# A change to a kernel

A Trainium2 kernel in raw Bass. Each change is traced through the code before it is run; then its result is given, and at the end why.

## The kernel

This version passes the check below. Parts that the changes do not touch are left out, as marked.

~~~python
from contextlib import ExitStack
import concourse.bass as bass
from concourse import mybir
F32 = mybir.dt.float32
BF16 = mybir.dt.bfloat16
I32 = mybir.dt.int32
U32 = mybir.dt.uint32
ALU = mybir.AluOpType
ACT = mybir.ActivationFunctionType
AX = mybir.AxisListType.X
P = 128
EPS = 1e-5
NEG = -1.0e38
class Chain:
    def __init__(self, eng, sem):
        self.eng, self.sem, self.n = eng, sem, 0
    def link(self, ins):
        self.n += 1
        ins.then_inc(self.sem, 1)
        self.eng.wait_ge(self.sem, self.n)
def build(nc, x_in, rms1_w, rms2_w, in_proj_w, conv_w, conv_b, x_proj_w, dt_proj_w, dt_proj_b,
          A_log, D_skip, out_proj_w, router_w, Wg, Wu, Wd, W_dq, W_uq, W_dkv, W_uk, W_uv, W_o,
          w_gate, w_up, w_down, out):
    NB, L, D = x_in.shape
    NT = NB * L // P
    TB = L // P
    DI = in_proj_w.shape[1] // 2
    CT = DI // P
    NS = A_log.shape[1]
# ... lines 30 to 36 left out
    NH, HS = 16, D // 16
    HG = 4
    HB = 2
    HL = HB * L
    QS = float(HS) ** -0.5
# ... lines 42 to 46 left out
    with ctx:
        def sb(name, shape, dt=F32):
            return ctx.enter_context(nc.sbuf_tensor(name, shape, dt))
        def sem(name):
            return ctx.enter_context(nc.semaphore(name))
        ps = ctx.enter_context(nc.psum_tensor("ps", [P, 8, 512], F32))
        def bank(k, n=1):
            return ps[:, k, :] if n == 1 else ps[:, k:k + n, :]
# ... lines 55 to 57 left out
        xT = sb("xT", [P, 2, L])
        stats = sb("stats", [P, NT, 6])
        mv = sb("mv", [P, NT, 2])
        small = sb("small", [P, 4, NT])
        ident = sb("ident", [P, P])
        cmask = sb("cmask", [P, L])
        identb = sb("identb", [P, P], BF16)
        kmask = sb("kmask", [P, P], BF16)
        neghalf = sb("neghalf", [P, NT])
        moew = sb("moew", [P, 2, 3, FF])
# ... lines 68 to 78 stand in the diff
        wtok = sb("wtok", [P, NT, NE])
        iota8 = sb("iota8", [P, NE])
        wqq = sb("wqq", [P, D])
        junk_r = sb("junk_r", [P, 2 * TB])
# ... lines 83 to 89 stand in the diff
            n = 1
            for s in shape:
                n *= s
            words = n if dt != BF16 else n // 2
            a = arena[:, at[0]:at[0] + words]
            at[0] += words
            assert at[0] <= ARENA, at[0]
            if dt != F32:
                a = a.bitcast(dt)
            names = " ".join(f"a{i}" for i in range(len(shape)))
            if len(shape) == 1:
                return a
            return a.rearrange(f"p ({names}) -> p {names}", **{f"a{i}": s for i, s in enumerate(shape)})
# ... lines 103 to 114 left out
        sel = carve([2 * NS, P], BF16)
# ... lines 116 to 124 left out
        bc3 = carve([HL], BF16)
# ... lines 126 to 131 left out
        at[0] = scan_from
        bs = carve([2, HL])
# ... lines 134 to 140 stand in the diff
        wflt = carve([3, HID])
        adq, auq, adkv, auk, auv, ao = (carve([P]) for _ in range(6))
# ... lines 143 to 145 left out
        hh = carve([2, FT, L])
        at[0] = 0
# ... lines 148 to 160 stand in the diff
        s_x = [sem(f"x_loaded{b}") for b in range(NB)]
        s_w = sem("mamba_weights_loaded")
# ... lines 163 to 171 left out
        s_wpc = sem("weight_prep_copied")
# ... lines 173 to 183 left out
        s_dts = sem("dt_ready")
        s_bc3 = sem("bc_split_ready")
# ... lines 186 to 191 stand in the diff
        s_dl = sem("delta_ready")
        s_dx = sem("dx_ready")
        s_bps = sem("b_broadcast_done")
        s_cps = sem("c_broadcast_done")
        s_bs = sem("b_copied")
# ... lines 197 to 199 left out
        s_hc = sem("hC_ready")
        s_ys = sem("y_summed")
# ... lines 202 to 226 left out
        s_fd = sem("ffn_down_done")
        s_fa = sem("ffn_added")
# ... lines 229 to 244 stand in the diff
        s_ot = sem("o_copied")
        s_ott = sem("o_transposed")
        s_ya = sem("attn_added")
        block = ctx.enter_context(nc.Block())
        def wait(eng, s, n):
            if not isinstance(n, int) or n > 0:
# ... lines 251 to 256 stand in the diff
                 (w2c[:, :], rms2_w.rearrange("(p o) -> p o", o=1)),
                 (ipw[:, :], in_proj_w), (dtw[0:RK, :], dt_proj_w), (rw[:, :], router_w),
# ... lines 259 to 261 left out
        for e in range(CT):
            rows = x_proj_w[e * P:e * P + P, :]
# ... lines 264 to 267 left out
        def turn(rows, cols=P):
# ... lines 269 to 272 left out
        for src, dst in ((0, wgT), (1, wuT), (2, None)):
# ... lines 274 to 278 left out
        prep += [(turn(QL), auq[:, 0:QL], ident[:], True, auqT[0:QL, :], 0),
                 (turn(P), ao[:, :], ident[:], True, aoT[:, :], 0),
                 (turn(P), adq[0:QL, :], auqT[0:QL, :], False, wqq[:], n0 + 1),
                 (turn(P), auqT[0:QL, :], adq[0:QL, :], False, aqqT[:, :], n0 + 1),
                 (turn(KVL), auk[:, 0:KVL], aqqT[:, :], False, akT[0:KVL, :], n0 + 4),
                 (turn(KVL), auv[:, 0:KVL], aoT[:, :], False, av[0:KVL, :], n0 + 2),
# ... lines 285 to 295 stand in the diff
            sp.sem_inc(s_acc, 2)
            for b in range(NB):
                sp.dma_start(x[:, tiles(b), :], xd[b]).then_inc(s_x[b], 16)
            for dst, src in (
# ... lines 300 to 304 left out
            ):
                sp.dma_start(dst, src).then_inc(s_aw, 16)
            with sp.Fori(0, NE // 2) as pair:
                e0 = pair * 2
                for k in range(2):
                    sp.wait_ge(s_dn, e0 * 4 + 4 * (k + 1))
                    e = e0 + k
                    for i, w in enumerate((Wg, Wu)):
                        sp.dma_start(moew[:, k, i, :],
# ... lines 314 to 319 stand in the diff
            sp.wait_ge(s_out, 16 * NB)
        @block.gpsimd
        def _(pool):
            G = nc.gpsimd
            ch = Chain(pool, s_pch)
            G.memset(ident[:], 0.0)
# ... lines 326 to 333 stand in the diff
            G.affine_select(out=cmask[:, L - P:L], in_=cmask[:, L - P:L], compare_op=ALU.is_ge, fill=NEG,
                            base=0, pattern=[[-1, P]], channel_multiplier=1)
            G.affine_select(out=kmask[:], in_=kmask[:], compare_op=ALU.is_ge, fill=NEG,
                            base=0, pattern=[[1, P]], channel_multiplier=-1)
            G.iota(iota8[:], pattern=[[1, NE]], base=0, channel_multiplier=0,
                   allow_small_or_imprecise_dtypes=True)
# ... lines 340 to 357 stand in the diff
                G.tensor_tensor(small[:, 2, col:col + width], small[:, src, col:col + width],
                                neghalf[:, col:col + width], ALU.pow).then_inc(s_rstd, 1)
            for h in range(HB):
                for c in range(HB):
                    b = HB * h + c
                    powers(5 * h + 2 * c + 1, TB * b, TB)
                    powers(5 * h + 2 * c + 2, TB * b, TB)
                for c in range(HB):
                    pool.wait_ge(s_dl, HB * h + c + 1)
                    G.tensor_tensor(dx[:, :, c * L:c * L + L], delta[:, :, c * L:c * L + L],
                                    xc[:, :, c * L:c * L + L], ALU.mult).then_inc(s_dx, 1)
                pool.wait_ge(s_dx, HB * h + HB)
                with pool.Fori(0, NS // 2) as pair:
                    n0 = pair * 2
                    for k in range(2):
                        n = n0 + (h * NS + k)
                        pool.wait_ge(s_bs, n + 1)
                        for e in range(CT):
                            pool.wait_ge(s_scan, 2 * n + e + 1)
# ... lines 377 to 385 stand in the diff
            ch = Chain(act, s_ach)
            for dst, src in loads:
                act.dma_start(dst, src).then_inc(s_w, 16)
            S.preload_act_table(ACT.Exp)
            act.wait_ge(s_w, 16 * len(loads))
            S.activation(aneg[:, :, :], aneg[:, :, :], ACT.Exp).then_inc(s_aexp, 1)
            act.wait_ge(s_aw, 16 * 9)
            S.copy(wflt[:, :, :], wint[:, :, :]).then_inc(s_wflt, 1)
            for h in range(HB):
                for c in range(HB):
                    b = HB * h + c
                    act.wait_ge(s_tr, b + 1)
                    S.activation(xT[:, c, :], bank(c), ACT.Copy, scale=w1c[:, 0:1]).then_inc(s_xT, 1)
                for c in range(HB):
                    b = HB * h + c
                    banks = ((2, 3, 4, 5), (6, 7, 0, 1))[c]
                    for e in range(CT):
                        act.wait_ge(s_ip, 4 * b + e + 1)
                        S.copy(xip[:, c, e, 4:4 + L], bank(banks[e])).then_inc(s_xi, 1)
                    for e in range(CT):
                        act.wait_ge(s_ip, 4 * b + 2 + e + 1)
                        S.activation(zs[:, e, c * L:c * L + L], bank(banks[2 + e]), ACT.Silu).then_inc(s_zs, 1)
                for c in range(HB):
                    b = HB * h + c
                    for e in range(CT):
                        act.wait_ge(s_cv, 2 * b + e + 1)
                        S.activation(xc[:, e, c * L:c * L + L], bank((2, 6)[c] + e), ACT.Silu,
                                     bias=convb[:, e:e + 1]).then_inc(s_xc, 1)
# ... lines 414 to 437 left out
                for c in range(HB):
                    b = HB * h + c
                    act.wait_ge(s_tr2, b + 1)
                    S.activation(h2T[:, b, :], bank(6 + c), ACT.Copy, scale=w2c[:, 0:1]).then_inc(s_h2T, 1)
                act.wait_ge(s_rx, h + 1)
                S.activation(small_r(h), small_r(h), ACT.Exp).then_inc(s_re, 1)
            act.wait_ge(s_wt, HB)
            S.preload_act_table(ACT.Silu)
            with act.Fori(0, NE // 2) as pair:
                e0 = pair * 2
                for j in range(2 * NB):
                    for f in range(FT):
# ... lines 450 to 452 left out
                        S.activation(sg[:, f % 2, :], bank(f % 2), ACT.Silu).then_inc(s_sg, 1)
            def ffn(p):
                for b in range(NB):
                    q = p * NB + b
                    act.wait_ge(s_ft, q + 1)
                    S.copy(xT[:, b % 2, :], bank(6 + b % 2)).then_inc(s_fxT, 1)
                    for f in range(HT):
                        m = q * HT + f
                        act.wait_ge(s_fg, m + 1)
                        wait(act, s_fh, m - 1)
                        S.activation(fsg[:, m % 2, :], bank(m % 2), ACT.Silu, scale=DQ).then_inc(s_fs, 1)
            ffn(0)
# ... lines 465 to 504 stand in the diff
            V = nc.vector
            ch = Chain(dve, s_dch)
            count = {"var": 0}
            def moments(src, b, n=TB):
# ... lines 509 to 515 left out
            def power(n):
                count["var"] += 1
                n.then_inc(s_var, 1)
                dve.wait_ge(s_rstd, count["var"])
# ... lines 520 to 527 left out
            V.tensor_copy(identb[:], ident[:])
            V.tensor_copy(sel[:, :, :], selr[:, :].unsqueeze(2).to_broadcast([P, 2 * NS, P]))
            for e in range(CT):
                for k in range(DC):
                    V.tensor_scalar(convd[:, e, k, :], ident[:], convw[:, e, k:k + 1], None, ALU.mult)
                last = V.tensor_scalar(dskd[:, e, :], ident[:], dsk[:, e:e + 1], None, ALU.mult)
# ... lines 534 to 549 stand in the diff
                    sl = slice(TB * b, TB * b + TB)
                    dve.wait_ge(s_x[b], 16)
                    moments(x, b)
                    power(V.tensor_scalar(small[:, 1, sl], mv[:, sl, 1], EPS, None, ALU.add))
# ... lines 554 to 566 left out
                for c in range(HB):
                    b = HB * h + c
                    cs = slice(c * L, c * L + L)
                    src = ps[0:96, (5, 1)[c], :]
# ... lines 571 to 577 left out
                for c in range(HB):
# ... lines 579 to 583 left out
                    V.scalar_tensor_tensor(u[:, c, :, :], v[:, c, :, :], -1.0, v[:, c, :, :],
                                           ALU.mult, ALU.min).then_inc(s_v, 1)
                for c in range(HB):
                    b = HB * h + c
                    dve.wait_ge(s_u, b + 1)
                    V.scalar_tensor_tensor(delta[:, :, c * L:c * L + L], v[:, c, :, :], 0.0, u[:, c, :, :],
                                           ALU.max, ALU.add).then_inc(s_dl, 1)
# ... lines 591 to 594 left out
                with dve.Fori(0, NS // 2) as pair:
                    n0 = pair * 2
                    for k in range(2):
                        n = n0 + (h * NS + k)
                        for e in range(CT):
                            dve.wait_ge(s_da, 2 * n + e + 1)
                            dve.wait_ge(s_dbx, 2 * n + e + 5)
                            dve.wait_ge(s_hc, 2 * n + e + 1)
                            V.tensor_tensor_scan(hst[:, e, :], dA[:, k, e, :], dBx[:, k, e, :], 0.0,
                                                 ALU.mult, ALU.add).then_inc(s_scan, 1)
                        dve.wait_ge(s_cps, n + 1)
# ... lines 606 to 616 stand in the diff
                    b = HB * h + c
                    dve.wait_ge(s_op, b + 1)
                    V.tensor_tensor(r[:, tiles(b), :], bank(4 + c).rearrange("p (j d) -> p j d", j=TB),
                                    r[:, tiles(b), :], ALU.add).then_inc(s_r, 1)
                dve.wait_ge(s_r, HB * h + HB)
                sl = slice(2 * TB * h, 2 * TB * h + 2 * TB)
# ... lines 623 to 637 left out
                V.tensor_tensor(sc, lg, m8.unsqueeze(2).to_broadcast([P, NTH, NE]), ALU.subtract).then_inc(s_rx, 1)
# ... lines 639 to 655 left out
            with dve.Fori(0, NE // 2) as pair:
# ... lines 657 to 664 left out
                def add(j):
# ... lines 666 to 680 left out
            def layernorm(b, k, done):
                sl = slice(TB * b, TB * b + TB)
# ... lines 683 to 688 left out
            def ffn(p):
                def head(b):
                    if p == 0:
                        ch.link(V.tensor_tensor(x[:, tiles(b), :], x[:, tiles(b), :], r[:, tiles(b), :], ALU.add))
                    else:
                        dve.wait_ge(s_ya, TB * (b + 1))
                    wait(dve, s_ft, p * NB + b - 1)
                    layernorm(b, b % 2, s_fn)
                def hid(b, f):
# ... lines 698 to 700 left out
                    if f == 0:
                        wait(dve, s_fd, p * NB + b - 1)
                    V.tensor_tensor(fhh[:, b % 2, f, :], fsg[:, m % 2, :], bank(2 + m % 2), ALU.mult).then_inc(s_fh, 1)
                def add(b):
                    q = p * NB + b
                    dve.wait_ge(s_fd, q + 1)
                    V.scalar_tensor_tensor(x[:, tiles(b), :], bank(4 + b % 2).rearrange("p (j d) -> p j d", j=TB),
                                           DQ * DQ, x[:, tiles(b), :], ALU.mult, ALU.add).then_inc(s_fa, 1)
                head(0)
                for b in range(NB):
                    if b + 1 < NB:
                        head(b + 1)
                    for f in range(HT):
                        hid(b, f)
                        if f == 1 and b:
                            add(b - 1)
# ... lines 717 to 766 stand in the diff
            T = nc.tensor
            def mm(o, l, rr, start=True, stop=True):
                return T.matmul(o, l, rr, start=start, stop=stop)
            pe.wait_ge(s_const, 2)
            pe.wait_ge(s_wflt, 1)
            pe.wait_ge(s_aw, 16 * 9)
# ... lines 773 to 779 stand in the diff
                    pe.wait_ge(s_rx, h)
                for c in range(HB):
                    b = HB * h + c
                    pe.wait_ge(s_nb, b + 1)
                    for j in range(TB):
                        last = T.transpose(ps[:, c, j * P:j * P + P], nb[:, c, j, :], ident[:])
                    last.then_inc(s_tr, 1)
                pe.wait_ge(s_xT, HB * h + HB)
                for c in range(HB):
                    banks = ((2, 3, 4, 5), (6, 7, 0, 1))[c]
                    for m in range(4):
                        mm(bank(banks[m]), ipw[:, m * P:m * P + P], xT[:, c, :]).then_inc(s_ip, 1)
# ... lines 792 to 812 left out
                for c in range(HB):
                    b = HB * h + c
                    pe.wait_ge(s_dts, b + 1)
                    for e in range(CT):
                        mm(bank((2, 6)[c] + e), dtw[0:RK, e * P:e * P + P], dts[0:RK, c, :]).then_inc(s_dtp, 1)
                pe.wait_ge(s_v, HB * h + HB)
                pe.wait_ge(s_bc3, HB * h + HB)
# ... lines 820 to 853 stand in the diff
                        for e in range(CT):
                            last = mm(ps[:, 4 + c, j * P:j * P + P], zs[:, e, c * L + j * P:c * L + j * P + P],
# ... lines 856 to 897 left out
            def ffn(p):
# ... lines 899 to 905 left out
                def gate_up(b, f):
                    m = (p * NB + b) * HT + f
                    wait(pe, s_fh, m - 1)
                    mm(bank(m % 2), wgT[:, f * P:f * P + P], xT[:, b % 2, :]).then_inc(s_fg, 1)
                    mm(bank(2 + m % 2), wuT[:, f * P:f * P + P], xT[:, b % 2, :]).then_inc(s_fu, 1)
                def down(b):
                    q = p * NB + b
                    pe.wait_ge(s_fh, q * HT + HT)
                    wait(pe, s_fa, q - 1)
# ... lines 915 to 927 left out
                            down(b - 1)
# ... lines 929 to 1017 stand in the diff
_INS = ["L0_attn_a_" + n for n in _INS] + ["L0_attn_b_" + n for n in
# ... lines 1019 to 1021 left out
def kernel(**inputs):
# ... lines 1023 to 1027 left out
    arrays, args = {}, []
    for name in _INS:
        a = _np.ascontiguousarray(inputs[name])
        arrays[f"in_{name}"] = a
        args.append(nc.dram_tensor(f"in_{name}", a.shape, _mybir.dt.from_np(a.dtype), kind="ExternalInput").ap())
# ... lines 1033 to 1036 left out
~~~

## The check

Each version is built for the chip and then run in the instruction-level simulator with its race detector on. The run must end, and the outputs must be finite and agree with the reference within bounds. A version can fail by a data race, a semaphore race, a deadlock, NaN or inf, wrong values, a read of memory that it has not written, or a refusal by the build. The simulator fills memory that was never written with NaN and refuses most reads of bytes that still belong to an earlier tile.

## Change 1, to the kernel above

~~~diff
--- before.py
+++ after.py
@@ -68,11 +68,8 @@
         wgT = sb("wgT", [P, HID])
         wuT = sb("wuT", [P, HID])
         wdT = sb("wdT", [P, HT, D])
-        wqm = sb("wqm", [P, HG, D])
         mT = sb("mT", [P, D])
         vx = sb("vx", [P, D])
-        hmask = sb("hmask", [P, HG])
-        hone = sb("hone", [P, HG])
         w1c = sb("w1c", [P, 1])
         w2c = sb("w2c", [P, 1])
         rw = sb("rw", [P, NE])
@@ -83,7 +80,7 @@
         rmax = sb("rmax", [P, 2 * TB, 8])
         ridx = sb("ridx", [P, 2 * TB, 8], U32)
         req = sb("req", [P, 2, 2 * TB, NE])
-        ARENA = 35 * 1024
+        ARENA = 38 * 1024
         arena = sb("arena", [P, ARENA])
         at = [0]
         def carve(shape, dt=F32):
@@ -134,7 +131,7 @@
         dA = carve([2, CT, HL])
         dBx = carve([2, CT, HL])
         hst = carve([CT, HL])
-        hC = carve([CT, HL])
+        hC = carve([2, CT, HL])
         assert v_to <= at[0]
         at[0] = scan_from
         wint = carve([3, HID], I32)
@@ -148,13 +145,20 @@
         fsg = carve([2, L])
         fhh = carve([2, HT, L])
         at[0] = 0
-        qm = carve([HG, L])
-        qa = carve([2, HG, L])
-        km = carve([2, HG, L])
-        vv = carve([2, TB, NH, 32])
-        pt = carve([2, HG, L])
-        ot = carve([HG, L])
-        zm = carve([TB, HG, P])
+        QR = 7 * HS
+        MR = QR + 3
+        qq = carve([NB, NH // 2, L], BF16)
+        kk = carve([NB, NH // 2, L], BF16)
+        vv = carve([NB, TB, NH, 32])
+        pt = carve([2, 4, L])
+        ot = carve([4, L])
+        qp = carve([2, 3, L], BF16)
+        qr = carve([2, L])
+        nm = carve([2, TB, 2, NH // 2])
+        nr = carve([2, TB, 2, NH // 2])
+        m3 = carve([2, TB, 2, 3, NH // 2], BF16)
+        mrow = carve([2, L], BF16)
+        onesr = carve([NH // 2, L], BF16)
         junk = carve([2, L])
         rs = carve([TB, NH])
         yn = carve([TB, D])
@@ -186,6 +190,8 @@
         s_dtp = sem("dt_proj_done")
         s_v = sem("softplus_input_ready")
         s_aexp = sem("exp_A_ready")
+        s_ones = sem("ones_placed")
+        s_vv1 = sem("values_cleared")
         s_vv0 = sem("attn_buffers_cleared")
         s_rs = sem("reciprocal_sum_ready")
         s_u = sem("softplus_log_ready")
@@ -229,16 +235,19 @@
         s_an = sem("attn_normalised")
         s_at = sem("attn_transposed")
         s_axT = sem("attn_xT_ready")
-        s_aq = sem("attn_q_done")
-        s_ak = sem("attn_k_done")
+        s_aq = sem("attn_qk_done")
         s_av = sem("attn_v_done")
-        s_qm = sem("q_masked")
-        s_km = sem("k_masked")
+        s_qh = sem("first_part_ready")
+        s_qr = sem("rest_ready")
+        s_qp = sem("parts_ready")
+        s_qk = [sem(f"qk_rows_placed{b}") for b in range(NB)]
         s_vv = sem("v_ready")
         s_s1 = sem("scores_q_major")
         s_mx = sem("row_max_ready")
-        s_zq = sem("q_with_max_done")
-        s_qa = sem("q_with_max_ready")
+        s_m3 = sem("max_parts_ready")
+        s_mt = sem("max_transposed")
+        s_mr = sem("max_rows_ready")
+        s_mp = [sem(f"max_rows_placed{b}") for b in range(NB)]
         s_s2 = sem("scores_k_major")
         s_ex = sem("exp_done")
         s_pv = sem("pv_done")
@@ -251,6 +260,7 @@
                 eng.wait_ge(s, n)
         def tiles(b):
             return slice(TB * b, TB * b + TB)
+        max_rows = bank(7).bitcast(BF16)[0:3 * NH, 0:L]
         def small_r(h):
             return wtok[:, 2 * TB * h:2 * TB * h + 2 * TB, :]
         loads = [(w1c[:, :], rms1_w.rearrange("(p o) -> p o", o=1)),
@@ -285,11 +295,30 @@
                  (turn(P), adkv[0:KVL, :], akT[0:KVL, :], False, mT[:], n0 + 5),
                  (turn(P), adkv[0:KVL, :], av[0:KVL, :], False, vx[:], n0 + 6)]
         NPREP = len(prep)
+        PAIRS, UNITS, LAG = NH // 2, (NH // 4) * TB, 2
+        steps = [("project", 0), ("project", 1)]
+        for a in range(NB * PAIRS + PAIRS + LAG):
+            b, j = divmod(a, PAIRS)
+            if b < NB:
+                steps.append(("maxima", b, j))
+                if j == PAIRS - 1:
+                    steps.append(("place_max", b))
+                if j == 3 and b + 2 < NB:
+                    steps.append(("project", b + 2))
+            for c in (2 * (a - PAIRS - LAG), 2 * (a - PAIRS - LAG) + 1):
+                if 0 <= c < NB * UNITS:
+                    steps.append(("unit", c))
+                    if c % UNITS == UNITS - 1:
+                        steps.append(("finish", c // UNITS))
+        def attend(**parts):
+            for name, *args in steps:
+                if name in parts:
+                    parts[name](*args)
         @block.sync
         def _(sp):
             sp.sem_inc(s_dbx, 4)
             sp.sem_inc(s_scan, 4)
-            sp.sem_inc(s_ys, 2)
+            sp.sem_inc(s_ys, 4)
             sp.sem_inc(s_hc, 2)
             sp.sem_inc(s_hm, 2)
             sp.sem_inc(s_dn, 8)
@@ -314,6 +343,23 @@
                                      w[bass.ds(e, 1), :, :].rearrange("e p f -> (e p) f")).then_inc(s_mw[k], 16)
                     sp.dma_start(moew[:, k, 2, :].rearrange("p (t d) -> p t d", t=FT),
                                  Wd[bass.ds(e, 1), :, :].rearrange("e (t p) d -> p (e t) d", p=P)).then_inc(s_mw[k], 16)
+            sp.wait_ge(s_vv0, 2)
+            for b in range(NB):
+                for r in range(2):
+                    sp.dma_start(kk[64 * r + QR:64 * r + MR, b, :, :], onesr[0:3, :, :]).then_inc(s_ones, 16)
+            def project(b):
+                for w, (dst, parts) in enumerate(((qq, (0, 0, 1, 0, 2, 1, 1)), (kk, (0, 1, 0, 2, 0, 1, 2)))):
+                    sp.wait_ge(s_qp, 2 * (2 * b + w) + 2)
+                    for n, part in enumerate(parts):
+                        for r in range(2):
+                            sp.dma_start(dst[64 * r + HS * n:64 * r + HS * n + HS, b, :, :],
+                                         qp[64 * r:64 * r + 64, w, part, :]).then_inc(s_qk[b], 16)
+            def place_max(b):
+                sp.wait_ge(s_mr, b + 1)
+                for r in range(2):
+                    sp.dma_start(qq[64 * r + QR:64 * r + MR, b, :, :],
+                                 mrow[3 * PAIRS * r:3 * PAIRS * (r + 1), b % 2, :]).then_inc(s_mp[b], 16)
+            attend(project=project, place_max=place_max)
             for b in range(NB):
                 sp.wait_ge(s_fa, NB + b + 1)
                 sp.dma_start(od[b], x[:, tiles(b), :]).then_inc(s_out, 16)
@@ -326,8 +372,6 @@
             G.memset(selr[:, :], 0.0)
             G.memset(cmask[:], 0.0)
             G.memset(kmask[:], 0.0)
-            G.memset(hmask[:], 0.0)
-            G.memset(hone[:], 0.0)
             ch.link(G.memset(neghalf[:], -0.5))
             G.affine_select(out=ident[:], in_=ident[:], compare_op=ALU.not_equal, fill=1.0, base=0,
                             pattern=[[-1, P]], channel_multiplier=1).then_inc(s_const, 1)
@@ -340,18 +384,6 @@
             for q in range(3):
                 ch.link(G.affine_select(out=selr[:, :], in_=selr[:, :], compare_op=ALU.not_equal, fill=1.0,
                                         base=-2 * NS * q, pattern=[[-1, 2 * NS]], channel_multiplier=1))
-            for g in range(4):
-                sl = slice(32 * g, 32 * g + 32)
-                ch.link(G.memset(hmask[sl, :], 1.0))
-                ch.link(G.affine_select(out=hmask[sl, :], in_=hmask[sl, :], compare_op=ALU.is_ge, fill=0.0,
-                                        base=0, pattern=[[-HS, HG]], channel_multiplier=1))
-                ch.link(G.affine_select(out=hmask[sl, :], in_=hmask[sl, :], compare_op=ALU.is_ge, fill=0.0,
-                                        base=HS - 1, pattern=[[HS, HG]], channel_multiplier=-1))
-                ch.link(G.affine_select(out=hone[sl, 0:HG - 1], in_=hone[sl, 0:HG - 1], compare_op=ALU.not_equal,
-                                        fill=1.0, base=-HS, pattern=[[-HS, HG - 1]], channel_multiplier=1))
-                ch.link(G.affine_select(out=hone[sl, HG - 1:HG], in_=hone[sl, HG - 1:HG],
-                                        compare_op=ALU.not_equal, fill=1.0, base=0,
-                                        pattern=[[-HS, 1]], channel_multiplier=1))
             pool.sem_inc(s_const, 1)
             def powers(n, col, width, src=1):
                 pool.wait_ge(s_var, n)
@@ -377,9 +409,32 @@
                             G.tensor_tensor(dBx[:, k, e, :], dx[:, e, :], bs[:, k, :],
                                             ALU.mult).then_inc(s_dbx, 1)
                 powers(5 * h + 5, 2 * TB * h, 2 * TB)
-            for p in range(3):
+            def ffn_powers(p):
                 for b in range(NB):
                     powers(5 * HB + NB * p + b + 1, TB * b, TB)
+            ffn_powers(0)
+            def project(b):
+                powers(5 * HB + NB + b + 1, TB * b, TB)
+                for w in range(2):
+                    n = 2 * b + w
+                    pool.wait_ge(s_qr, n + 1)
+                    if b:
+                        pool.wait_ge(s_qk[b - 1], 16 * 14 * (w + 1))
+                    G.tensor_copy(qp[:, w, 1, :], qr[:, w, :]).then_inc(s_qp, 1)
+                    pool.wait_ge(s_qp, 2 * n + 1)
+                    G.tensor_tensor(qp[:, w, 2, :], qr[:, w, :], qp[:, w, 1, :], ALU.subtract).then_inc(s_qp, 1)
+            def place_max(b):
+                k = b % 2
+                pool.wait_ge(s_mx, (b + 1) * NH * TB)
+                wait(pool, s_mt, b - 1)
+                src, rest = nm[:, k, :, :, :], nr[:, k, :, :, :]
+                first, second, third = (m3[:, k, :, :, c, :] for c in range(3))
+                ch.link(G.tensor_copy(first, src))
+                ch.link(G.tensor_tensor(rest, src, first, ALU.subtract))
+                ch.link(G.tensor_copy(second, rest))
+                G.tensor_tensor(third, rest, second, ALU.subtract).then_inc(s_m3, 1)
+            attend(project=project, place_max=place_max)
+            ffn_powers(2)
         @block.scalar
         def _(act):
             S = nc.scalar
@@ -465,40 +520,33 @@
             def project(b):
                 act.wait_ge(s_at, b + 1)
                 S.copy(xT[:, b % 2, :], bank(7)).then_inc(s_axT, 1)
-                act.wait_ge(s_aq, b + 1)
-                for i in range(HG):
-                    S.activation(qm[:, i, :], bank(7), ACT.Copy, scale=hmask[:, i:i + 1]).then_inc(s_qm, 1)
-                act.wait_ge(s_ak, b + 1)
-                for i in range(HG):
-                    S.activation(km[:, b % 2, i, :], bank(7), ACT.Identity, scale=hmask[:, i:i + 1],
-                                 bias=hone[:, i:i + 1]).then_inc(s_km, 1)
+                for w in range(2):
+                    act.wait_ge(s_aq, 2 * b + w + 1)
+                    if b:
+                        act.wait_ge(s_qk[b - 1], 16 * 14 * (w + 1))
+                    S.copy(qp[:, w, 0, :], bank(7)).then_inc(s_qh, 1)
                 act.wait_ge(s_av, b + 1)
-                S.copy(vv[:, b % 2, :, :, 0:HS], bank(7).rearrange("p (t h d) -> p t h d", t=TB, d=HS)).then_inc(s_vv, 1)
-            def with_max(b):
-                for i in range(HG):
-                    act.wait_ge(s_zq, HG * b + i + 1)
-                    S.copy(qa[:, b % 2, i, :], bank(7)).then_inc(s_qa, 1)
-            def exps(b, i):
-                for kt in range(TB):
-                    m = (b * HG + i) * TB + kt
-                    if m >= 2:
-                        act.wait_ge(s_pv, m - 1)
-                    for g in range(4):
-                        act.wait_ge(s_s2, 4 * m + g + 1)
-                        S.activation(pt[:, kt % 2, g, kt * P:L], ps[:, g, kt * P:L], ACT.Exp).then_inc(s_ex, 1)
-                act.wait_ge(s_pv, (b * HG + i + 1) * TB)
-                wait(act, s_ott, b * TB if i == 0 else 0)
-                S.copy(ot[:, i, :], bank(6)).then_inc(s_ot, 1)
+                S.copy(vv[:, b, :, :, 0:HS], bank(7).rearrange("p (t h d) -> p t h d", t=TB, d=HS)).then_inc(s_vv, 1)
+            def place_max(b):
+                act.wait_ge(s_mt, b + 1)
+                if b >= 2:
+                    act.wait_ge(s_mp[b - 2], 32)
+                S.copy(mrow[0:3 * NH, b % 2, :], max_rows).then_inc(s_mr, 1)
+            def unit(c):
+                kt = c % TB
+                wait(act, s_pv, c - 1)
+                for q in range(2):
+                    act.wait_ge(s_s2, 2 * c + q + 1)
+                    S.activation(pt[:, c % 2, 2 * q:2 * q + 2, kt * P:L], ps[:, 2 * q:2 * q + 2, kt * P:L],
+                                 ACT.Exp).then_inc(s_ex, 1)
+                if kt == TB - 1:
+                    b, n = c // UNITS, c // TB
+                    act.wait_ge(s_pv, c + 1)
+                    wait(act, s_ott, b * TB)
+                    S.copy(ot[:, n % 4, :], bank(6)).then_inc(s_ot, 1)
             act.wait_ge(s_fa, NB)
-            project(0)
-            with_max(0)
-            for b in range(NB):
-                if b + 1 < NB:
-                    project(b + 1)
-                for i in range(HG):
-                    exps(b, i)
-                if b + 1 < NB:
-                    with_max(b + 1)
+            act.wait_ge(s_vv0, 2)
+            attend(project=project, place_max=place_max, unit=unit)
             ffn(1)
         @block.vector
         def _(dve):
@@ -534,16 +582,13 @@
             last.then_inc(s_dconst, 1)
             for n, (src, _, _, _, dst, _) in enumerate(prep):
                 dve.wait_ge(s_wp, n + 1)
-                if n == NPREP - 2:
-                    V.tensor_scalar(dst, src, QS, None, ALU.mult).then_inc(s_wpc, 1)
+                if n in (NPREP - 2, NPREP - 6):
+                    V.tensor_scalar(dst.rearrange("p (r d j) -> p j r d", r=2, d=HS),
+                                    src.rearrange("p (j r d) -> p j r d", r=2, d=HS),
+                                    QS if n == NPREP - 2 else 1.0,
+                                    None, ALU.mult).then_inc(s_wpc, 1)
                 else:
                     V.tensor_copy(dst, src).then_inc(s_wpc, 1)
-            V.memset(wqm[:, :, :], 0.0).then_inc(s_wpc, 1)
-            dve.wait_ge(s_wpc, NPREP + 1)
-            for i in range(HG):
-                V.tensor_copy(wqm[:, i, :].rearrange("p (g w) -> p g w", w=32)[:, :, HS * i:HS * i + HS],
-                              wqq[:].rearrange("p (g w) -> p g w", w=32)[:, :, HS * i:HS * i + HS]
-                              ).then_inc(s_wpc, 1)
             for h in range(HB):
                 for c in range(HB):
                     b = HB * h + c
@@ -606,11 +651,11 @@
                         for e in range(CT):
                             dve.wait_ge(s_scan, 2 * n + e + 5)
                             dve.wait_ge(s_ys, 2 * n + e + 1)
-                            V.tensor_tensor(hC[:, e, :].rearrange("p (c l) -> p c l", c=HB),
+                            V.tensor_tensor(hC[:, k, e, :].rearrange("p (c l) -> p c l", c=HB),
                                             hst[:, e, :].rearrange("p (c l) -> p c l", c=HB),
                                             bank(4, 2), ALU.mult).then_inc(s_hc, 1)
                 for e in range(CT):
-                    dve.wait_ge(s_ys, 2 * NS * (h + 1) + e + 1)
+                    dve.wait_ge(s_ys, 2 * NS * (h + 1) + e + 3)
                     V.tensor_tensor(zs[:, e, :].rearrange("p (c l) -> p c l", c=HB), bank(2 * e, 2),
                                     zs[:, e, :].rearrange("p (c l) -> p c l", c=HB), ALU.mult).then_inc(s_yg, 1)
                 for c in range(HB):
@@ -717,50 +762,41 @@
                 add(NB - 1)
             ffn(0)
             dve.wait_ge(s_fa, NB)
-            V.memset(vv[:, :, :, :, :], 0.0)
-            ch.link(V.memset(zm[:, :, :, :], 0.0))
-            for k in range(2):
-                last = V.memset(vv[:, k, :, :, HS:HS + 1], 1.0)
-            last.then_inc(s_vv0, 1)
-            def norm(b):
+            last = V.memset(vv[:, :, :, :, :].rearrange("p b t h w -> p (b t h) w"), 0.0)
+            V.memset(onesr[:, :, :], 1.0).then_inc(s_vv0, 1)
+            last.then_inc(s_vv1, 1)
+            dve.wait_ge(s_vv1, 1)
+            V.memset(vv[:, :, :, :, :].rearrange("p b t h w -> p (b t h) w")[:, :, HS:HS + 1], 1.0).then_inc(s_vv0, 1)
+            def project(b):
                 wait(dve, s_at, b - 1)
                 layernorm(b, b % 2, s_an)
-            def maxima(b, i):
+                for w in range(2):
+                    dve.wait_ge(s_qh, 2 * b + w + 1)
+                    wait(dve, s_qp, 2 * (2 * b + w - 2) + 2)
+                    V.tensor_tensor(qr[:, w, :], bank(7), qp[:, w, 0, :], ALU.subtract).then_inc(s_qr, 1)
+            def maxima(b, j):
                 for qt in range(TB):
-                    for g in range(4):
-                        m = ((b * HG + i) * TB + qt) * 4 + g
-                        w = (qt + 1) * P
+                    w = (qt + 1) * P
+                    for r in range(2):
+                        m = ((b * PAIRS + j) * TB + qt) * 2 + r
                         dve.wait_ge(s_s1, m + 1)
-                        if b and i == 0 and qt == 0 and g == 0:
-                            dve.wait_ge(s_zq, HG * b)
-                        col = 32 * g + HS * ((i + 1) % HG)
+                        if b >= 2 and m % (2 * PAIRS * TB) == 0:
+                            dve.wait_ge(s_m3, b - 1)
                         wait(dve, s_mx, m - 1)
-                        V.tensor_tensor_reduce(out=junk[:, m % 2, 0:w], in0=ps[:, 4 + m % 2, 0:w], in1=cmask[:, L - w:L],
-                                               scale=-1.0, scalar=3.0e38, op0=ALU.add, op1=ALU.min,
-                                               accum_out=zm[:, qt, i, col:col + 1]).then_inc(s_mx, 1)
+                        V.tensor_tensor_reduce(out=junk[:, m % 2, 0:w], in0=ps[:, 4 + m % 2, 0:w],
+                                               in1=cmask[:, L - w:L], scale=-1.0, scalar=3.0e38,
+                                               op0=ALU.add, op1=ALU.min,
+                                               accum_out=nm[:, b % 2, qt, r, j:j + 1]).then_inc(s_mx, 1)
             def finish(b):
                 for qt in range(TB):
                     dve.wait_ge(s_ott, b * TB + qt + 1)
-                    o4 = bank(7).rearrange("p (i g w) -> p i g w", i=HG, g=4)
-                    V.reciprocal(rs[:, qt, :].rearrange("p (i g) -> p i g", i=HG), o4[:, :, :, HS]).then_inc(s_rs, 1)
+                    o = bank(7).rearrange("p (h w) -> p h w", w=32)
+                    V.reciprocal(rs[:, qt, :], o[:, :, HS]).then_inc(s_rs, 1)
                     dve.wait_ge(s_rs, b * TB + qt + 1)
-                    yv = yn[:, qt, :].rearrange("p (g i d) -> p i g d", g=4, i=HG)
-                    for i in range(HG):
-                        last = V.tensor_tensor(
-                            yv[:, i, :, :], o4[:, i, :, 0:HS],
-                            rs[:, qt, HG * i:HG * i + HG].unsqueeze(2).to_broadcast([P, 4, HS]), ALU.mult)
-                    ch.link(last)
+                    ch.link(V.tensor_tensor(yn[:, qt, :].rearrange("p (h d) -> p h d", d=HS), o[:, :, 0:HS],
+                                            rs[:, qt, :].unsqueeze(2).to_broadcast([P, NH, HS]), ALU.mult))
                     V.tensor_tensor(x[:, TB * b + qt, :], x[:, TB * b + qt, :], yn[:, qt, :], ALU.add).then_inc(s_ya, 1)
-            norm(0)
-            for i in range(HG):
-                maxima(0, i)
-            for b in range(NB):
-                if b + 1 < NB:
-                    norm(b + 1)
-                for i in range(HG):
-                    if b + 1 < NB:
-                        maxima(b + 1, i)
-                finish(b)
+            attend(project=project, maxima=maxima, finish=finish)
             ffn(1)
         @block.tensor
         def _(pe):
@@ -773,7 +809,7 @@
             for n, (o, l, rr, turned, _, need) in enumerate(prep):
                 wait(pe, s_wpc, max(need, n - 7))
                 (T.transpose(o, l, rr) if turned else mm(o, l, rr)).then_inc(s_wp, 1)
-            pe.wait_ge(s_wpc, NPREP + 1 + HG)
+            pe.wait_ge(s_wpc, NPREP)
             pe.wait_ge(s_dconst, 1)
             for h in range(HB):
                 if h:
@@ -820,34 +856,42 @@
                 for e in range(CT):
                     for c in range(HB):
                         mm(bank(2 * e + c), dskd[:, e, :], xc[:, e, c * L:c * L + L], stop=False)
-                def broadcast(bk, row, done):
+                def ysum(k, e, stop):
                     for c in range(HB):
-                        last = mm(bank(bk + c), sel[0:96, row, :], bc3[0:96, c * L:c * L + L])
-                    last.then_inc(done, 1)
-                def ysum(e, stop):
+                        last = mm(bank(2 * e + c), ident[:], hC[:, k, e, c * L:c * L + L], start=False, stop=stop)
+                    last.then_inc(s_ys, 1)
+                def row(n):
+                    return sel[0:96, bass.ds(n, 1), :].rearrange("p o q -> p (o q)")
+                def spread_b(n):
+                    pe.wait_ge(s_bs, n + h * NS)
                     for c in range(HB):
-                        last = mm(bank(2 * e + c), ident[:], hC[:, e, c * L:c * L + L], start=False, stop=stop)
-                    last.then_inc(s_ys, 1)
-                broadcast(6, 0, s_bps)
-                broadcast(4, NS, s_cps)
-                with pe.Fori(1, NS, 1) as n:
+                        last = mm(bank(6 + c), row(n), bc3[0:96, c * L:c * L + L])
+                    last.then_inc(s_bps, 1)
+                def state(n, k):
                     gn = n + h * NS
-                    pe.wait_ge(s_bs, gn)
-                    for c in range(HB):
-                        last = mm(bank(6 + c), sel[0:96, bass.ds(n, 1), :].rearrange("p o q -> p (o q)"),
-                                  bc3[0:96, c * L:c * L + L])
-                    last.then_inc(s_bps, 1)
-                    pe.wait_ge(s_hc, 2 * gn + 1)
-                    ysum(0, False)
                     pe.wait_ge(s_hc, 2 * gn + 2)
                     for c in range(HB):
-                        last = mm(bank(4 + c), sel[0:96, bass.ds(n + NS, 1), :].rearrange("p o q -> p (o q)"),
-                                  bc3[0:96, c * L:c * L + L])
+                        last = mm(bank(4 + c), row(n + NS), bc3[0:96, c * L:c * L + L])
                     last.then_inc(s_cps, 1)
-                    ysum(1, False)
+                    for e in range(CT):
+                        ysum(1 - k, e, False)
+                for bk, r0, done in ((6, 0, s_bps), (4, NS, s_cps)):
+                    for c in range(HB):
+                        last = mm(bank(bk + c), sel[0:96, r0, :], bc3[0:96, c * L:c * L + L])
+                    last.then_inc(done, 1)
+                spread_b(1)
+                spread_b(2)
+                state(1, 1)
+                with pe.Fori(1, NS // 2 - 1) as pair:
+                    for k in range(2):
+                        spread_b(pair * 2 + k + 1)
+                        state(pair * 2 + k, k)
+                spread_b(NS - 1)
+                state(NS - 2, 0)
+                state(NS - 1, 1)
+                pe.wait_ge(s_hc, 2 * NS * (h + 1) + 2)
                 for e in range(CT):
-                    pe.wait_ge(s_hc, 2 * NS * (h + 1) + 1 + e)
-                    ysum(e, True)
+                    ysum(1, e, True)
                 pe.wait_ge(s_yg, 2 * h + 2)
                 for c in range(HB):
                     for j in range(TB):
@@ -929,89 +973,80 @@
                 down(NB - 1)
             ffn(0)
             pe.wait_ge(s_fa, NB)
+            bank7_read = [None]
+            def bank7(reader, count):
+                if bank7_read[0]:
+                    for s, n in bank7_read[0]:
+                        pe.wait_ge(s, n)
+                bank7_read[0] = list(zip(reader, count))
             def project(b):
                 pe.wait_ge(s_an, b + 1)
-                wait(pe, s_qa, HG * b)
-                wait(pe, s_ya, TB * (b - 1))
+                bank7((s_axT,), (b + 1,))
                 for j in range(TB):
                     last = T.transpose(ps[:, 7, j * P:j * P + P], nb[:, b % 2, j, :], ident[:])
                 last.then_inc(s_at, 1)
-                pe.wait_ge(s_axT, b + 1)
-                mm(bank(7), wqq[:], xT[:, b % 2, :]).then_inc(s_aq, 1)
-                pe.wait_ge(s_qm, HG * b + HG)
-                mm(bank(7), mT[:], xT[:, b % 2, :]).then_inc(s_ak, 1)
-                pe.wait_ge(s_km, HG * b + HG)
+                for w, weight in enumerate((wqq, mT)):
+                    bank7((s_qh, s_qr), (2 * b + w + 1,) * 2)
+                    mm(bank(7), weight[:], xT[:, b % 2, :]).then_inc(s_aq, 1)
+                bank7((s_vv,), (b + 1,))
                 for j in range(TB):
                     last = mm(ps[:, 7, j * P:j * P + P], xT[:, b % 2, j * P:j * P + P], vx[:])
                 last.then_inc(s_av, 1)
-            def query_major(b, i):
+            def maxima(b, j):
+                if j == 0:
+                    pe.wait_ge(s_qk[b], 16 * 28)
                 for qt in range(TB):
-                    for g in range(4):
-                        m = ((b * HG + i) * TB + qt) * 4 + g
-                        gs = slice(32 * g, 32 * g + 32)
+                    for r in range(2):
+                        m = ((b * PAIRS + j) * TB + qt) * 2 + r
+                        rows = slice(64 * r, 64 * r + QR)
                         wait(pe, s_mx, m - 1)
-                        mm(ps[:, 4 + m % 2, 0:(qt + 1) * P], qm[gs, i, qt * P:qt * P + P],
-                           km[gs, b % 2, i, 0:(qt + 1) * P]).then_inc(s_s1, 1)
-            def with_max(b):
-                pe.wait_ge(s_mx, (b + 1) * HG * TB * 4)
-                pe.wait_ge(s_vv, b + 1)
-                for i in range(HG):
-                    wait(pe, s_qa, HG * b + i)
-                    mm(bank(7), wqm[:, i, :], xT[:, b % 2, :], stop=False)
-                    for qt in range(TB):
-                        last = mm(ps[:, 7, qt * P:qt * P + P], zm[:, qt, i, :], ident[:], start=False,
-                                  stop=(qt == TB - 1))
-                    last.then_inc(s_zq, 1)
-            def key_major(b, i):
-                def scores(kt):
-                    m = (b * HG + i) * TB + kt
-                    for g in range(4):
-                        gs = slice(32 * g, 32 * g + 32)
-                        wait(pe, s_ex, 4 * (m - 1) + g + 1)
-                        mm(ps[:, g, kt * P:L], km[gs, b % 2, i, kt * P:kt * P + P],
-                           qa[gs, b % 2, i, kt * P:L], stop=False)
-                    for g in range(4):
-                        mm(ps[:, g, kt * P:kt * P + P], identb[:], kmask[:], start=False).then_inc(s_s2, 1)
-                def values(kt):
-                    m = (b * HG + i) * TB + kt
-                    pe.wait_ge(s_ex, 4 * (m + 1))
-                    if kt == 0:
-                        wait(pe, s_ot, b * HG + i)
-                    for g in range(4):
-                        last = mm(ps[32 * g:32 * g + 32, 6, kt * P:L], vv[:, b % 2, kt, HG * g + i, :],
-                                  pt[:, kt % 2, g, kt * P:L], start=(kt == 0), stop=(kt == TB - 1))
-                    last.then_inc(s_pv, 1)
-                scores(0)
-                for kt in range(TB):
-                    if kt + 1 < TB:
-                        scores(kt + 1)
-                    values(kt)
+                        mm(ps[:, 4 + m % 2, 0:(qt + 1) * P], qq[rows, b, j, qt * P:qt * P + P],
+                           kk[rows, b, j, 0:(qt + 1) * P]).then_inc(s_s1, 1)
+            def place_max(b):
+                pe.wait_ge(s_m3, b + 1)
+                bank7((s_mr,), (b + 1,))
+                for qt in range(TB):
+                    last = T.transpose(max_rows[:, qt * P:qt * P + P],
+                                       m3[:, b % 2, qt, :, :, :].rearrange("p r c j -> p (r c j)"), identb[:])
+                last.then_inc(s_mt, 1)
+            def scores(c):
+                b, u, kt = c // UNITS, c // TB % 4, c % TB
+                if c % UNITS == 0:
+                    pe.wait_ge(s_mp[b], 32)
+                for q in range(2):
+                    wait(pe, s_ex, 2 * (c - 1) + q + 1)
+                    for r in range(2):
+                        rows = slice(64 * r, 64 * r + MR)
+                        mm(ps[:, 2 * q + r, kt * P:L], kk[rows, b, 2 * u + q, kt * P:kt * P + P],
+                           qq[rows, b, 2 * u + q, kt * P:L], stop=False)
+                    for r in range(2):
+                        last = mm(ps[:, 2 * q + r, kt * P:kt * P + P], identb[:], kmask[:], start=False)
+                    last.then_inc(s_s2, 1)
+            def values(c):
+                b, u, kt = c // UNITS, c // TB % 4, c % TB
+                pe.wait_ge(s_ex, 2 * c + 2)
+                if kt == 0:
+                    wait(pe, s_ot, c // TB)
+                for g in range(4):
+                    last = mm(ps[32 * g:32 * g + 32, 6, kt * P:L], vv[:, b, kt, 4 * u + g, :],
+                              pt[:, c % 2, g, kt * P:L], start=(kt == 0), stop=(kt == TB - 1))
+                last.then_inc(s_pv, 1)
+            def unit(c):
+                if c % UNITS == 0:
+                    scores(c)
+                if c % UNITS != UNITS - 1:
+                    scores(c + 1)
+                values(c)
             def finish(b):
-                pe.wait_ge(s_ot, HG * (b + 1))
+                pe.wait_ge(s_ot, 4 * (b + 1))
                 for qt in range(TB):
-                    wait(pe, s_ya, b * TB + qt)
-                    if qt == 0:
-                        wait(pe, s_vv, min(b + 2, NB))
-                    for i in range(HG):
-                        last = T.transpose(ps[:, 7, i * P:i * P + P], ot[:, i, qt * P:qt * P + P], ident[:])
+                    bank7((s_ya,), (b * TB + qt + 1,))
+                    for u in range(4):
+                        last = T.transpose(ps[:, 7, u * P:u * P + P], ot[:, u, qt * P:qt * P + P], ident[:])
                     last.then_inc(s_ott, 1)
-            pe.wait_ge(s_vv0, 1)
-            project(0)
-            for i in range(HG):
-                query_major(0, i)
-            with_max(0)
-            for b in range(NB):
-                if b + 1 < NB:
-                    project(b + 1)
-                pe.wait_ge(s_qa, HG * (b + 1))
-                for i in range(HG):
-                    if b + 1 < NB:
-                        query_major(b + 1, i)
-                    key_major(b, i)
-                finish(b)
-                if b + 1 < NB:
-                    pe.wait_ge(s_ya, TB * (b + 1))
-                    with_max(b + 1)
+            pe.wait_ge(s_vv0, 2)
+            pe.wait_ge(s_ones, 16 * 2 * NB)
+            attend(project=project, maxima=maxima, place_max=place_max, unit=unit, finish=finish)
             ffn(1)
 _INS = ["hidden_states", "rms1_w", "rms2_w", "in_proj_w", "conv_w", "conv_b", "x_proj_w", "dt_proj_w",
         "dt_proj_b", "A_log", "D_skip", "out_proj_w", "router_w", "Wg", "Wu", "Wd"]
~~~

### Trace

**Step 1. Hunks in order.** Sizes implied: L=512, TB=4, HS=8, NH=16, NB=4, HB=2.
- `wqm`, `hmask`, `hone` go; `ARENA` is 38*1024 words.
- - `hC` gains a second slot.
- The attention buffers are recarved: `qq`, `kk` in bf16 for all b, plus `qp`, `qr`, `nm`, `nr`, `m3`, `mrow`, `onesr`.
- Semaphores: `s_ones`, `s_vv1`, `s_qh`, `s_qr`, `s_qp`, `s_qk[b]`, `s_m3`, `s_mt`, `s_mr`, `s_mp[b]` come; `s_qm`, `s_km`, `s_zq`, `s_qa`, `s_ak` go.
- `max_rows` is a bf16 view of bank 7; `steps`/`attend` give one schedule.
- Sync: `s_ys` starts at 4; DMAs fill `qq`, `kk`.
- Pool: mask building goes; `project`, `place_max` come.
- Scalar: `project`, `place_max`, `unit`.
- Vector: `wqq` is permuted, `hC[:, k, e]`, new `maxima`, `finish`.
- Tensor: the scan is regrouped as `spread_b`/`state`; attention is rewritten with `bank7`.

**Step 2. Arena space.** Words: qq, kk, vv 8192 each (24576); pt 4096; ot 2048; qp 1536; qr 1024; nm, nr 128 each; m3 192; mrow 512; onesr 2048; junk 1024; rs 64; yn 512. The sum is 37888 against 38912, so the attention carve fits. The scan carve grows 2048 words from a base that fitted 35840, which also fits. The whole SBUF total cannot be formed, as several `sb` lines are left out.

**Step 3. Scan order and counts.** Does a vector write of `hC[k]` overrun a tensor read? Vector at (n,e) waits `s_ys >= 2n+e+1`. With 4 preloaded, 2n+e-3 real increments are needed, which is exactly ysum(n-2,e), the same slot.
- n=0: nothing is needed.
- n=2, e=0: count 1, supplied by `state(1, 1)` calling ysum(0,0).
- Last: `2*NS*(h+1)+e+3` needs the real count 2NS(h+1)+e-1, the final ysum of e.

`state(n)` waits `s_hc >= 2*gn+2`; less the preload of 2 this is every hC through n-1, so banks 4 and 5 are free. `spread_b(n+1)` waits until B copy n has read banks 6 and 7. Deadlock? With `state(n-1)` issued, C of n-1 is present and ysum(n-2) is queued, while hC(n-1) needs only ysum(n-3). No cycle appears; the scalar engine's B copies are in left-out lines.

**Step 4. Head layout.** `wqq` and `mT` are permuted by `"p (r d j) -> p j r d"`, so q and k rows are 64r+8d+j for head 2j+r. Indices NPREP-6 and NPREP-2 are indeed wqq and mT in the printed list, and aqqT is computed apart from wqq. The DMA takes 64 partitions of `qp` into 8 partitions × (8,512): flat source order (8d+j, l) equals destination order (d,j,l). Values use head `4*u+g` with bank g=2q+r and j=2u+q, so 4u+g=2j+r. `finish` reads columns (h w), h=4u+g. Layout agrees throughout.

**Step 5. Max rows.** m3 columns are 24r+8c+j; the transpose yields 48 bf16 rows in bank 7, and `mrow[24r:24r+24]` lands as (c,j,l) on rows 56..58 of each half. The matching `kk` rows are ones from `onesr`, and the tensor engine waits `s_ones` for all 8 DMAs. The Trainium skill says a transpose writes its input dtype to PSUM and ScalarE may read any dtype there; bf16 output, unit step and even runs that start on a 4-byte boundary are safe.

**Step 6. Bank 7 and PSUM sharing.** Each `bank7(...)` waits for the previous readers: axT, then qh and qr, then vv, mr, or ya. Scalar and vector both read bank 7 in `project`, but vector waits `s_qh`, so they do not overlap. Maxima rows r=0 and r=1 go to banks 4 and 5; scores go to banks 2q+r, distinct for concurrent row tiles. No conflict found.

**Step 7. Unit pipeline.** c=0 comes at a=10, after `place_max(0)` at a=7. c=15 falls at a=17, followed by `finish(0)`; c=63 falls at a=41, the last trip of range(42). `pt[c%2]` is reused after `s_pv >= c-1`, i.e. values(c-2). At c=19 `ot` waits `s_ott >= 4`, given by finish(0), already issued. All engines walk the same list, so no waiting cycle shows.

**Step 8. Reuse of `qp`.** Who protects `qp[w]` when b grows? Scalar and Pool both wait `s_qk[b - 1]` at `16 * 14 * (w + 1)`. Sync's `project(b)` issues 14 DMAs for w=0 and 14 for w=1, all `then_inc(s_qk[b], 16)`. Trip b=0: w=0 DMAs follow `s_qp >= 2`, w=1 DMAs follow `s_qp >= 4`. Between the two groups Sync waits only on Pool's counts, never on completion of the first group. Hence up to 28 DMAs are in flight on `s_qk[0]`.

Trip b=1, w=0: scalar waits `s_qk[0] >= 224`. Is 224 reachable with a w=0 DMA unfinished? If 13 of group 0 are done (208) and one of group 1 is done (16), the sum is 224. The skill's DMA page states exactly this hazard: in-flight DMAs sharing a semaphore let a threshold pass before the earlier one has landed, and completion is not FIFO per issuing engine.

Does another line close it? `s_aq` at 2b+w+1 comes from the tensor engine, whose `project(1)` waits `s_an`, `s_vv`, `s_axT`, none tied to the group-0 DMAs. The tensor wait `s_qk[b] >= 16*28` is in `maxima`, which comes after both `project(0)` and `project(1)` in `steps`. So nothing closes it: `S.copy(qp[:, 0, 0, :], ...)` may overwrite a source still being read, and the wait can be met by different increments.

**Step 9. Same question for the other DMA semaphores.** `s_mp[b]` is waited at 32, its full total; `s_ones` at 128, full; the w=1 wait at 448 is full. Only the w=0 threshold is partial. For b=2 and 3 `maxima(b-2,0)` has demanded only `s_qk[b-2]` in full; `project(2)` comes after `maxima(0, 3)` and still needs `s_qk[1]`, so the partial wait recurs there.

**Step 10. Remaining places.** `nm` slot reuse waits `s_m3 >= b-1` at m%64==0; `m3` waits `s_mt`; `mrow` waits `s_mp[b-2]`; `qr` waits Pool's `s_qp`; `xT` reuse follows scalar's own `s_av` wait. `vv` ones follow the clear through `s_vv1`. Pool's power counts 15..18 for attention follow 11..14 of ffn(0) and precede 19..22. These hold.

**Step 11. Weighing.** The one open fault is the w=0 wait on `s_qk[b - 1]` at 224, which both groups of DMAs can satisfy. It is structural, so a race detector can report it without an unlucky schedule, and the wait itself comes before the overwrite of `qp` it would allow. The remaining doubt is whether the detector treats DMAs of one issuing queue as ordered. The forecast is a semaphore race.

Verdict before the run: it fails with a semaphore race (chance of passing: 30 in 100).

### Result

The version failed with a semaphore race.

~~~text
SemaphoreRace: Activation (I-968) waits for semaphore $182 qk_rows_placed0 >= 224, which can be met by SP (I-115) (incremented it to 16), SP (I-116) (incremented it to 32), SP (I-117) (incremented it to 48), SP (I-118) (incremented it to 64), SP (I-119) (incremented it to 80), SP (I-120) (incremented it to 96), SP (I-121) (incremented it to 112), SP (I-122) (incremented it to 128), SP (I-123) (incremented it to 144), SP (I-124) (incremented it to 160), SP (I-125) (incremented it to 176), SP (I-126) (incremented it to 192), SP (I-127) (incremented it to 208), SP (I-128) (incremented it to 224) and also by SP (I-119) (incremented it to 80), SP (I-120) (incremented it to 96), SP (I-121) (incremented it to 112), SP (I-122) (incremented it to 128), SP (I-123) (incremented it to 144), SP (I-124) (incremented it to 160), SP (I-125) (incremented it to 176), SP (I-126) (incremented it to 192), SP
~~~

## Trying a fix

Step 8 found it: Activation's wait on qk_rows_placed0 for 224 counts I-115 to I-128, the `w = 0` group, yet a set starting at I-119 also meets it (its end is cut). Pool has the same slip. Both must await all 28 DMAs, 448.

~~~diff
--- before.py
+++ after.py
@@ -420,5 +420,5 @@
                     pool.wait_ge(s_qr, n + 1)
                     if b:
-                        pool.wait_ge(s_qk[b - 1], 16 * 14 * (w + 1))
+                        pool.wait_ge(s_qk[b - 1], 16 * 28)
                     G.tensor_copy(qp[:, w, 1, :], qr[:, w, :]).then_inc(s_qp, 1)
                     pool.wait_ge(s_qp, 2 * n + 1)
@@ -524,5 +524,5 @@
                     act.wait_ge(s_aq, 2 * b + w + 1)
                     if b:
-                        act.wait_ge(s_qk[b - 1], 16 * 14 * (w + 1))
+                        act.wait_ge(s_qk[b - 1], 16 * 28)
                     S.copy(qp[:, w, 0, :], bank(7)).then_inc(s_qh, 1)
                 act.wait_ge(s_av, b + 1)
~~~

Only 28 finished DMAs give 448, so no other set meets either wait, and every read of `qp` from the earlier batch has ended. All 28 need only `s_qp` counts from `project(b - 1)`, so the later wait closes no cycle. No space or semaphore is added. What remains is a second fault behind this one, in the rewritten attention or its numbers; none shows in the printed lines. Chance of passing: 83 in 100.

The patched version passed the check.

The run confirms that waiting for 448 on both engines closes the semaphore race; the patched version was not run on a chip. The patch cures the fault, with more order than needed: the `w = 0` copy now also waits for the `w = 1` DMAs. Awaiting all 28 is not a must: a semaphore per group in `s_qk` would keep that overlap. Nor must Pool wait for 448 to protect `qp`: its wait follows `s_qr`, which Vector raises after `s_qh`, and Activation raises `s_qh` only after its own wait for 448. Whether the check would accept Activation's hunk alone was not tested.

## Why change 1 failed

The deciding rule is on the Trainium skill's DMA page: DMAs in flight on one semaphore can fill each other's count. Before the change, `qm` and `km` came from engine copies counted by `s_qm` and `s_km`, with no DMA. A chip would be exposed too (not run): by that page, slowest dims of 64 and 8 likely give k = 8, and the sequencer posts 8 of each DMA's 16 at once.

The trace in hindsight. The forecast was right, and step 8 decided it: its search for another line that closes the gap rightly ended at the tensor engine's wait for 16*28, which stands in `maxima`, after both early projections. Step 9 rightly singled out the w=0 threshold: 448, 32 and 128 are full totals.

The result settles the doubt left in step 11: the detector does not take DMAs issued by SP as completing in order. The recurrence for `project(2)` named in step 9 has the same cause, and the patched version removes it.

Step 2's sizes rest on input shapes not printed, and step 3 left the scalar engine's B copies to left-out lines.

To carry over. When several DMAs increment one semaphore, check that each wait asks for everything that can be in flight on it; a wait for the first group's share needs that group to have its own semaphore, or the later group held back until the first has landed or the wait has passed.
